# A change to a kernel

A Trainium2 kernel in raw Bass. Each change is traced through the code before it is run; then its result is given, and at the end why.

## The inputs

From the reference program:

~~~python
kernel_name = 'mk_lm_tower_d1_tok_ids1024_r4_c0cdb6'
~~~

The reference program's inputs, by name, type and shape:

~~~text
x: int32 [4, 1024]
L0_tok_coeff_weight: float32 [50257, 4]
L0_tok_base_embed_weight: float32 [4, 256]
L0_tok_lang_bias: float32 [4, 256]
L0_attn_Wv: float32 [256, 256]
L0_attn_bv: float32 [256]
L0_attn_Wo: float32 [256, 256]
L0_attn_bo: float32 [256]
L0_ffn_moe_router: float32 [256, 8]
L0_ffn_moe_w13: float32 [8, 256, 1024]
L0_ffn_moe_w2: float32 [8, 512, 256]
~~~

## The kernel

This version passes the check below. Parts that the changes do not touch are left out, as marked.

~~~python
import math
from contextlib import ExitStack
import concourse.bass as bass
from concourse import mybir
F32 = mybir.dt.float32
BF16 = mybir.dt.bfloat16
F16 = mybir.dt.float16
I32 = mybir.dt.int32
U32 = mybir.dt.uint32
ALU = mybir.AluOpType
ACT = mybir.ActivationFunctionType
X = mybir.AxisListType.X
ds = bass.ds
P = 128
NBATCH, S, D = 4, 1024, 256
T = NBATCH * S
NT = T // P
KT = S // P
H = 16
DK = D // H
NB = 4
NA = NB + 1
E, FF = 8, 512
PART = 32
NSPLIT = 6
HG = H // 4
XR0 = 64
XC0 = XR0 + NA
# ... lines 29 to 38 left out
DE = D + E
# ... lines 40 to 43 left out
WIDE, BUFS, RING = 3, 2, 4
EARLY = 3
GROUPS = NBATCH * HG
GITEMS = 4 * 2 * KT
GQUADS = GITEMS // 4
# ... lines 49 to 56 left out
class Carve:
    def __init__(self, room):
        self.room, self.at = room, 0
    def __call__(self, name, shape, dt=F32):
# ... lines 61 to 63 left out
        view = self.room[0:shape[0], self.at:self.at + words]
        self.at += -(-words // 8) * 8
        assert self.at <= self.room.shape[1], (name, self.at, self.room.shape)
# ... lines 67 to 76 left out
        self.eng, self.sem, self.n = eng, sem, 0
# ... lines 78 to 81 left out
def attention(g, ins, out, sem, tmp, early, late, initial):
    PS, w13, w2 = g.PS, ins["w13"], ins["w2"]
    wo_s = g.shared[:, EARLY * 4 * D + RING * WIDE * 512:].rearrange("p (c d) -> p c d", c=2)
    base_s, lb_s, cst_s = early("base_s", [NB, D]), early("lb_s", [NB, D]), early("cst_s", [NB, D])
    bt, bc, msum = g.bt_ext[:, 0:D], early("bc", [NB, D]), early("msum", [NB, 2])
    wvT_s, bc_bc = early("wvT_s", [P, 2, D]), early("bc_bc", [P, 2, NB, NB])
    m5T, bv_s = early("m5T", [P, 2, NA]), early("bv_s", [P, 2])
    rep, kmov, m5_rows = early("rep", [P, 2, PART]), early("kmov", [P, 2, H, PART]), early("m5_rows", [P, 2, PART])
# ... lines 90 to 96 stand in the diff
    tmax, csum, tvar, tseed = late("tmax", [P, KT]), late("csum", [P, KT]), late("tvar", [P, KT]), late("tseed", [P, KT], I32)
    trstd, tt = late("trstd", [P, KT]), late("tt", [P, KT])
    kq = late("kq", [QROWS, H])
    z_c, xa = xtok[:, :, XC0:XROWS], xtok[:, :, XR0:XC0]
# ... lines 101 to 107 stand in the diff
    ak_mm, ak_copied, xq_copied = sem("ak_mm"), sem("ak_copied"), sem("xq_copied")
    own_mm, own_read, krb_ready = sem("own_mm"), sem("own_read"), sem("krb_ready")
    consts_ready, heads_in = sem("consts_ready"), sem("heads_in")
# ... lines 111 to 114 left out
    assert tmp.at >= XBUF * XW
    qf = tmp("qf", [P, 2, S], BF16)
    bo_wide, m_blk = tmp("bo_wide", [P, 2, H]), tmp("m_blk", [P, 2, 2, 2, NJ, NB])
# ... lines 118 to 121 left out
    z, z_blk = tmp("z", [P, 2, 4, NJ // 2, NB]), tmp("z_blk", [P, 2, 2, P])
    h1s, xn, rows = tmp("h1s", [P, 2, 2, DE]), tmp("xn", [P, 2, D]), tmp("rows", [P, 2, 2, XW], I32)
# ... lines 124 to 145 left out
    tmp.at = max(tmp.at, EXPERTS_ROOM)
# ... lines 147 to 149 left out
    u_mm, u_read, u_step, qf_ready = sem("u_mm"), sem("u_read"), sem("u_step"), sem("qf_ready")
# ... lines 151 to 156 left out
    rank_mm, rank_read, pos_ready = sem("rank_mm"), sem("rank_read"), sem("pos_ready")
# ... lines 158 to 163 left out
    blk_ready, pair_mm, pair_copied = sem("blk_ready"), sem("pair_mm"), sem("pair_copied")
# ... lines 165 to 168 left out
    ACC, UB = 6, 7
# ... lines 170 to 173 left out
    for e in range(E):
        for c in range(2):
# ... lines 176 to 181 stand in the diff
        piece = w_raw[:, n % WB, :]
        return piece if n < W13 else piece.rearrange("p (c d) -> p c d", c=4)
    def pieces_of(grp):
        return range(BESIDE * grp // GROUPS, BESIDE * (grp + 1) // GROUPS)
# ... lines 186 to 192 stand in the diff
    def tile_of(grp, kk):
        return KT * (grp // HG) + 2 * (grp % HG) + kk
    def sync(sp):
        out_rows = out[0:T].rearrange("(t p) d -> p t d", p=P)
# ... lines 197 to 209 left out
        def weights_and_keys():
# ... lines 211 to 213 left out
            for n in range(NB):
# ... lines 215 to 220 left out
            sp.dma_start(g.woT_s[:, :, 0:D], ins["woT"].rearrange("(c p) e -> p c e", p=P)).then_inc(later_in, 16)
            sp.dma_start(wo_s, ins["wo"].rearrange("(c p) d -> p c d", p=P)).then_inc(wo_in, 16)
            sp.wait_ge(kr_ready, 2)
# ... lines 224 to 231 stand in the diff
            sp.wait_ge(heads_ready, 1)
            for b in range(1, NBATCH):
                sp.dma_start(g.xT[0:XR0, S * b:S * b + S], g.xT[0:XR0, 0:S]).then_inc(heads_in, 16)
        if initial:
            weights_and_keys()
        for grp in range(GROUPS):
            for n in pieces_of(grp):
                load(n)
            if grp == 0:
                if initial:
# ... lines 242 to 251 left out
        store_x(GROUPS - 2)
        store_h(GROUPS - 1)
# ... lines 254 to 260 stand in the diff
    def tensor(pe):
        def query_product(grp, half):
            n, b, hg = 2 * grp + half, grp // HG, grp % HG
            if n >= 1:
                pe.wait_ge(u_read, n)
            if initial and half == 0 and grp == 1:
                pe.wait_ge(pair_copied, KT // 2)
            if initial and half == 0 and hg == 0:
# ... lines 269 to 272 left out
            pe.matmul(PS[:, UB, :], g.krb[:, b % 2, P * hg:P * hg + P],
                      g.xq[:, S * b + 512 * half:S * b + 512 * half + 512], start=True, stop=True).then_inc(u_mm, 1)
        def scores(u):
            if u >= BUFS:
# ... lines 277 to 283 stand in the diff
                r, k0 = slice(32 * slot, 32 * slot + 32), S * (grp // HG) + P * kt
                last = pe.matmul(PS[:, WIDE * (u % BUFS) + i, :], g.ak[r, k0:k0 + P],
                                 qf[r, grp % 2, 512 * c:512 * c + 512], start=True, stop=True)
            last.then_inc(scores_ready, 1)
        def sums(quad):
            grp, kt, c, _ = place_of(4 * quad)
            if quad % GQUADS == 0 and grp >= 1:
                pe.wait_ge(acc_copied, grp)
            if initial and quad % (HG * GQUADS) == 0:
                pe.wait_ge(va_ready, grp // HG + 1)
            pe.wait_ge(exp_done, (4 * quad + 3) // WIDE + 1)
            for slot in range(4):
                last = pe.matmul(PS[32 * slot:32 * slot + 32, ACC, :], g.va[:, KT * (grp // HG) + kt, c, :],
                                 prob[:, (4 * quad + slot) % (RING * WIDE), :],
                                 start=kt == 0 and c == 0, stop=kt == KT - 1 and c == 1)
            last.then_inc(summed, 1)
        def fold(grp):
            pe.wait_ge(acc_copied, grp + 1)
            pe.wait_ge(u_read, min(2 * grp + 4, 2 * GROUPS))
            if grp >= 1:
# ... lines 304 to 310 stand in the diff
            batch = preparing(grp, 2)
            if batch is not None:
                pe.wait_ge(own_read, batch + 1)
            for i in range(4):
                last = pe.matmul(PS[:, UB, 64 * i:64 * i + 64], acc_s[:, P * i:P * i + P],
                                 g.fold_sel[:], start=True, stop=True)
            last.then_inc(folded, 1)
        def turn(grp):
            pe.wait_ge(fold_read, grp + 1)
            for kk in range(2):
                last = pe.transpose(PS[0:NR, UB, ZT + P * kk:ZT + P * kk + P],
                                    z[:, grp % 2, 2 * kk:2 * kk + 2].rearrange("p h j n -> p (h j n)"), g.ident[:])
            last.then_inc(z_turned, 1)
        def tile_rows(grp, kk):
            t = tile_of(grp, kk)
            if initial and grp == 0:
# ... lines 327 to 329 left out
            if initial and grp == HG:
# ... lines 331 to 335 left out
            pe.matmul(PS[:, UB, 0:DE], g.xT[0:XROWS, P * t:P * t + P], g.resid[:], start=True, stop=False)
            pe.matmul(PS[:, UB, 0:DE], z_blk[:, grp % 2, kk, :], g.pair[:, t % KT, :], start=False, stop=True).then_inc(h_mm, 1)
        def last_residuals():
            for kk in range(2):
                t = tile_of(LAST, kk)
                pe.matmul(PS[:, kk, 0:DE], g.xT[0:XROWS, P * t:P * t + P], g.resid[:], start=True, stop=False)
        def last_rows():
            pe.wait_ge(z_placed, LAST + 1)
            for kk in range(2):
                t = tile_of(LAST, kk)
                pe.matmul(PS[:, kk, 0:DE], z_blk[:, LAST % 2, kk, :], g.pair[:, t % KT, :], start=False, stop=True).then_inc(h_mm, 1)
# ... lines 347 to 352 left out
        def rank(grp):
            pe.wait_ge(chosen_ready, grp + 1)
            pe.wait_ge(u_read, min(2 * grp + 6, 2 * GROUPS))
            batch = preparing(grp + 1, 1)
            if batch is not None:
                pe.wait_ge(xT_copied, 2 * batch + 1)
            batch = preparing(grp + 1, 2)
            if batch is not None:
# ... lines 361 to 366 stand in the diff
        def pair_product(k):
# ... lines 368 to 375 stand in the diff
            last.then_inc(pair_mm, 1)
        def router_mean():
            pe.wait_ge(later_in, 64)
            pe.wait_ge(u_read, 2)
            for c in range(2):
                last = pe.matmul(PS[:, UB, 0:E], g.ones[:], g.rt_s[:, c, :], start=c == 0, stop=c == 1)
            last.then_inc(router_mm, 1)
        def router_products():
            pe.wait_ge(wo_in, 16)
            pe.wait_ge(router_copied, 1)
            for c in range(2):
                for k in range(2):
                    pe.matmul(PS[:, UB, 16 + E * c:16 + E * c + E], wo_s[:, k, P * c:P * c + P], rc[:, k, :],
                              start=k == 0, stop=k == 1)
            for k in range(2):
                last = pe.matmul(PS[0:NB, UB, 48:48 + E], g.bcT[:, k, :], rc[:, k, :], start=k == 0, stop=k == 1)
            last.then_inc(router_mm, 1)
        def bias_rows():
            pe.wait_ge(router_copied, 4)
            for c in range(2):
                pe.matmul(PS[0:H, UB, 64:64 + DE], g.m_rep[:, :, NB], g.woT_s[:, c, :], start=c == 0, stop=False)
            pe.matmul(PS[0:H, UB, 64:64 + D], g.ones[0:1, 0:H], g.bo_s[:], start=False, stop=False)
            for c in range(2):
                last = pe.matmul(PS[0:H, UB, 64 + D:64 + DE], bo_wide[:, c, :], rc[:, c, :], start=False, stop=c == 1)
            last.then_inc(router_mm, 1)
        def turn_tokens(batch, half, bank):
# ... lines 402 to 411 left out
        def own_scores(batch, bank):
            pe.wait_ge(xT_copied, 2 * batch + 2)
# ... lines 414 to 417 left out
        def weights_and_keys():
            pe.wait_ge(dve_out, BC)
            for c in range(2):
                last = pe.transpose(PS[:, 0, NB * c:NB * c + NB], bc[:, P * c:P * c + P], g.ident[0:NB, 0:NB])
            last.then_inc(pe_step, 1)
            pe.wait_ge(dve_out, BCT)
            pe.wait_ge(wv_in, 16)
            for c in range(2):
                for k in range(2):
                    last = pe.matmul(PS[:, 1, NB * c:NB * c + NB], wvT_s[:, k, P * c:P * c + P], g.bcT[:, k, :],
                                     start=k == 0, stop=k == 1)
            last.then_inc(pe_step, 1)
            pe.wait_ge(dve_out, PROD)
            for k in range(2):
                last = pe.matmul(PS[:, 3, 0:NB * NB], g.ones[:], bc_bc[:, k].rearrange("p m n -> p (m n)"),
                                 start=k == 0, stop=k == 1)
            last.then_inc(pe_step, 1)
            pe.wait_ge(dve_out, KMOV)
            for k in range(2):
                last = pe.matmul(PS[XR0:XC0, 4, :], m5T[:, k, :], kmov[:, k].rearrange("p h r -> p (h r)"),
                                 start=k == 0, stop=k == 1)
            last.then_inc(pe_step, 1)
            for k in range(2):
                last = pe.matmul(PS[0:PART, 6, :], m5_rows[:, k, :], kmov[:, k].rearrange("p h r -> p (h r)"),
                                 start=k == 0, stop=k == 1)
            last.then_inc(pe_step, 1)
            pe.wait_ge(dve_out, MMASK)
            for k in range(2):
# ... lines 446 to 451 stand in the diff
        def after(quad):
            grp, at = quad // GQUADS, quad % GQUADS
            if initial and grp == 0:
                if at == 0:
                    router_mean()
                if at == 1:
                    router_products()
                if at == 3:
                    bias_rows()
# ... lines 461 to 468 stand in the diff
                if at == f:
                    fold(grp - 1)
                if at == f + 1:
                    turn(grp - 1)
                if at in (f + 3, second):
                    tile_rows(grp - 1, int(at == second))
            if at in (f + 7, f + 9) and 1 <= grp < GROUPS - 1:
                query_product(grp + 1, int(at == f + 9))
            if at in (8, 10) and grp == 0:
                query_product(1, int(at == 10))
            ready = max(12, f + 10)
            if at == ready and preparing(grp, 1):
                pe.wait_ge(u_read, 2 * grp + 4)
                turn_tokens(preparing(grp, 1), 0, UB)
            if at == ready and preparing(grp, 2):
                pe.wait_ge(u_read, 2 * grp + 4)
                turn_keys(preparing(grp, 2), UB)
            if at == ready and initial and grp == GROUPS - HG:
                pe.wait_ge(u_read, 2 * grp + 4)
                worst_own()
            if at == (10 if grp == LAST else 14) and grp >= 1:
                rank(grp - 1)
            if at == 15 and preparing(grp, 1):
                pe.wait_ge(rank_read, grp)
                turn_tokens(preparing(grp, 1), 1, UB)
            if at == 15 and preparing(grp, 2):
                pe.wait_ge(rank_read, grp)
                own_scores(preparing(grp, 2), UB)
        def first_gap(grp):
            return next(at for at in (1, 2, 3) if gap_follows(GQUADS * grp + at))
        def gap_follows(quad):
# ... lines 500 to 512 stand in the diff
        quad, waiting = 0, None
        for u in range(UNITS):
# ... lines 515 to 542 left out
    def gpsimd(pool):
# ... lines 544 to 563 left out
        def constants():
# ... lines 565 to 580 left out
            step(pool.iota(g.iota_i[:, 0:ECOLS], [[0, ECOLS // 2], [2 * P, 2]], 2 * T, 2))
            step(pool.tensor_copy(g.spare_row[:], g.iota_i[:, 0:ECOLS]))
            step(pool.iota(g.pair_no[:], [[2 * P, NT], [1, 2]], 0, 2))
            step(pool.memset(g.blank[:], 4 * T))
            pool.sem_inc(consts_ready, 1)
        if initial:
# ... lines 587 to 595 left out
            gather(3)
            constants()
        pool.memset(z_blk[:], 0.0).then_inc(blk_zeroed, 1)
# ... lines 599 to 605 stand in the diff
            if initial and grp == GROUPS - HG:
                pool.wait_ge(krb_ready, NBATCH)
            for n in pieces_of(grp):
# ... lines 609 to 629 left out
    def scalar(act):
        token_units = {(GITEMS * HG * (batch - 1) + 4 * 12) // WIDE: batch for batch in range(1, NBATCH)} if initial else {}
        gap_units = {(GITEMS * (grp + 2) + 4 * 9) // WIDE: grp for grp in range(GROUPS - 2)}
# ... lines 633 to 635 left out
        def high(n):
            act.wait_ge(w_in[n % WB], 16 * (n // WB + 1))
            act.copy(pieces[n][1], raw(n)).then_inc(w_hi, 1)
        def exponents(batch):
            act.wait_ge(submax, batch + 1)
            act.activation(g.cw[:, KT * batch:KT * batch + KT], g.cw[:, KT * batch:KT * batch + KT], ACT.Exp).then_inc(exped, 1)
        def first_tokens():
# ... lines 643 to 648 stand in the diff
            act.wait_ge(ak_mm, 1)
            act.wait_ge(xq_set, 1)
            act.copy(g.xq[0:32, 0:S].rearrange("p (j r) -> p j r", j=NJ),
                     PS[0:32, 2, :].bitcast(BF16).rearrange("p (r j) -> p j r", j=NJ)).then_inc(xq_copied, 1)
            act.copy(g.ak[:, 0:S], PS[:, 2, :].bitcast(BF16)).then_inc(ak_copied, 1)
        if initial:
            first_tokens()
        for u in range(UNITS):
# ... lines 657 to 659 left out
            n, buf, at = len(unit_items(u)), WIDE * (u % BUFS), WIDE * (u % RING)
            act.activation(prob[:, at:at + n, :].rearrange("p n q -> p (n q)"),
# ... lines 662 to 676 left out
        act.copy(rows_h[:, LAST % 2, :, 0:D], xn[:]).then_inc(halved, 1)
# ... lines 678 to 681 left out
    def vector(dve):
        link = Chain(dve, dve_step)
        def query_features(grp, half):
            n = 2 * grp + half
            dve.wait_ge(u_mm, n + 1)
            dve.tensor_copy(u1[:], PS[:, UB, :]).then_inc(u_step, 1)
            dve.wait_ge(u_step, 2 * n + 1)
            dve.scalar_tensor_tensor(ures[:], u1[:], g.part_c[:, 0:1], PS[:, UB, :], ALU.mult, ALU.add).then_inc(u_read, 1)
            dve.wait_ge(u_read, n + 1)
            dve.tensor_copy(u2[:], ures[:]).then_inc(u_step, 1)
            dve.wait_ge(u_step, 2 * n + 2)
            if half == 0 and grp >= 2:
                dve.wait_ge(scores_ready, (GITEMS * (grp - 1) - 1) // WIDE + 1)
            dve.scalar_tensor_tensor(qf[:, grp % 2, 512 * half:512 * half + 512], u2[:], g.part_c[:, 1:2], ures[:],
                                     ALU.mult, ALU.add).then_inc(qf_ready, 1)
            dve.wait_ge(qf_ready, n + 1)
        def fold_out(grp):
            dve.wait_ge(folded, grp + 1)
            sums = PS[:, UB, 0:256].rearrange("p (i s r) -> p i s r", i=4, s=8)
            dve.reciprocal(rden[:], sums[:, :, :, NB]).then_inc(rden_step, 1)
# ... lines 702 to 716 left out
        def copy_rows(grp, kk):
# ... lines 718 to 720 left out
            dve.tensor_copy(h1s[:, grp % 2, kk, :], PS[:, kk if grp == LAST else UB, 0:DE]).then_inc(h_copied, 1)
        def choose(grp):
# ... lines 723 to 733 left out
            dve.tensor_tensor(chosen[:], picked[:, 0:2, :], picked[:, 2:4, :], ALU.add).then_inc(chosen_ready, 1)
# ... lines 735 to 783 left out
        def weigh(grp):
# ... lines 785 to 788 left out
            dve.scalar_tensor_tensor(w[:, :, 1], gap[:, grp % 2, 1, :], -1.0, w[:, :, 0], ALU.add, ALU.mult).then_inc(rows_ready, 1)
        def rank_read_out(grp):
# ... lines 791 to 794 left out
            dve.tensor_tensor(place[:].rearrange("p t e -> p (t e)"), PS[:, UB, TRI:TRI + 2 * E],
                              now.rearrange("p t e -> p (t e)"), ALU.add).then_inc(rank_read, 1)
# ... lines 797 to 810 left out
        def tiles_out():
# ... lines 812 to 828 left out
            dve.tensor_tensor(row[:], over[:], g.row_no[:], ALU.add).then_inc(row_ready, 1)
# ... lines 830 to 853 left out
        def tokens_shifted(batch):
            cw = g.cw[:, KT * batch:KT * batch + KT]
            dve.wait_ge(gathered[batch], 16 * KT)
            link(dve.tensor_reduce(tmax[:], cw, X, ALU.max))
            dve.tensor_tensor(cw, cw, tmax[:].unsqueeze(2).to_broadcast([P, KT, NB]), ALU.subtract).then_inc(submax, 1)
# ... lines 859 to 870 left out
        def tokens_normal(batch):
# ... lines 872 to 882 left out
            dve.tensor_tensor(xtok[:, :, XROWS:QROWS].rearrange("p t (n m) -> p t n m", n=NA),
                              xa.unsqueeze(3).to_broadcast([P, KT, NA, NA]),
                              xa.unsqueeze(2).to_broadcast([P, KT, NA, NA]), ALU.mult).then_inc(xtok_ready, 1)
        def tokens_split(batch):
# ... lines 887 to 895 left out
            dve.tensor_copy(ak_rep[:], ak_one[:].unsqueeze(2).to_broadcast([P, KT, 4, PART])).then_inc(ak_ready, 1)
        def tokens_out(batch, half):
            dve.wait_ge(xT_mm, 2 * batch + half + 1)
            dve.tensor_copy(g.xT[XR0:QROWS, S * batch + 512 * half:S * batch + 512 * half + 512],
                            PS[XR0:QROWS, UB, :]).then_inc(xT_copied, 1)
        def keys_out(batch):
            dve.wait_ge(ak_mm, batch + 1)
            dve.tensor_copy(g.ak[:, S * batch:S * batch + S], PS[:, UB, :].bitcast(BF16)).then_inc(ak_copied, 1)
            dve.tensor_copy(g.xq[0:32, S * batch:S * batch + S].rearrange("p (j r) -> p j r", j=NJ),
                            PS[0:32, UB, :].bitcast(BF16).rearrange("p (r j) -> p j r", j=NJ)).then_inc(xq_copied, 1)
# ... lines 906 to 910 left out
        def shift_rows(batch):
# ... lines 912 to 914 left out
            dve.tensor_scalar(g.krb[PART:PART + H, batch % 2, :], g.pat[:], shift_p[:, batch:batch + 1], None, ALU.mult).then_inc(krb_ready, 1)
        def worst_ready():
            dve.tensor_reduce(all_own[:], own[:, 2, :].unsqueeze(1), X, ALU.max).then_inc(all_ready, 1)
        def flag_out():
# ... lines 919 to 921 left out
            dve.tensor_scalar(g.flag[:], worst[:, 1:2], -1.0, 1.0, ALU.mult, ALU.add).then_inc(flag_set, 1)
        def weights_and_keys():
# ... lines 924 to 942 left out
            dve.memset(kq[XR0:QROWS, :], 0.0).then_inc(kr_ready, 1)
            dve.memset(rep[:], 0.0)
            dve.memset(m5_rows[:], 0.0)
            dve.wait_ge(pe_step, 1)
# ... lines 947 to 950 left out
            dve.memset(g.xq[:].bitcast(U32), ONE_PAIR).then_inc(xq_set, 1)
            dve.wait_ge(pe_step, 2)
# ... lines 953 to 955 left out
            link(dve.tensor_scalar(rep[:, :, 0:NSPLIT * NA].rearrange("p c (s n) -> p c s n", n=NA),
                                   m5T[:].unsqueeze(2).to_broadcast([P, 2, NSPLIT, NA]), 1.0 / DK ** 0.5, None, ALU.mult))
            dve.tensor_copy(m5_rows[:, :, 0:NSPLIT * NA].rearrange("p c (s n) -> p c s n", n=NA),
                            m5T[:].unsqueeze(2).to_broadcast([P, 2, NSPLIT, NA]))
            for c in range(2):
                last = dve.tensor_tensor(kmov[:, c], rep[:, c].unsqueeze(1).to_broadcast([P, H, PART]),
                                         head_mask[:, c].unsqueeze(2).to_broadcast([P, H, PART]), ALU.mult)
            give(last)
            for c in range(2):
                dve.tensor_tensor(mmask[:, c], m5T[:, c].unsqueeze(1).to_broadcast([P, H, NA]),
                                  head_mask[:, c].unsqueeze(2).to_broadcast([P, H, NA]), ALU.mult)
            link(dve.tensor_scalar(mod_i[:], mod_i[:], DK - 1, None, ALU.bitwise_and))
            give(dve.tensor_scalar(mod_sel[:], mod_i[:], 0.0, None, ALU.is_equal))
            dve.wait_ge(pe_step, 3)
            link(dve.tensor_scalar(g.vb[:], PS[:, 3, 0:NB * NB], 1.0 / D, None, ALU.mult))
            dve.memset(ak_one[:, :, NSPLIT * NA:PART], 0.0)
            dve.wait_ge(const_ready, 3)
            dve.tensor_copy(g.row_no[:], g.iota_p[:])
            link(dve.tensor_scalar(g.iota_p[:], g.iota_p[:], PART - 1, None, ALU.bitwise_and))
            link(dve.tensor_copy(g.part_r[:], g.iota_p[:]))
            for col, lowest in ((0, 3 * NA), (1, 5 * NA)):
                dve.tensor_scalar(g.part_c[:, col:col + 1], g.part_r[:], float(lowest), -1.0, ALU.is_ge, ALU.mult)
            dve.memset(g.pat[:], 0.0).then_inc(dve_step, 1)
            link.n += 1
            dve.wait_ge(dve_step, link.n)
            ones_at = g.pat[:].rearrange("p (h r) -> p h r", h=H)[:, :, 0:NSPLIT * NA]
            ones_at = ones_at.rearrange("p h (s n) -> p h s n", n=NA)[:, :, :, NB]
            dve.tensor_copy(ones_at, g.ident[0:H, 0:H].unsqueeze(2).to_broadcast([H, H, NSPLIT]))
# ... lines 984 to 1001 stand in the diff
            dve.wait_ge(pe_step, 6)
            dve.tensor_copy(g.m_rep[:].rearrange("p h n -> p (h n)"), PS[:, 5, 0:H * NA])
        def pair_blocks(k):
            for c in range(2):
                last = dve.tensor_tensor(m_blk[:, k % 2, c], g.m_rep[:, 2 * k:2 * k + 2, 0:NB].unsqueeze(2).to_broadcast([P, 2, NJ, NB]),
                                         g.j_mask[:, c].unsqueeze(1).unsqueeze(3).to_broadcast([P, 2, NJ, NB]), ALU.mult)
            last.then_inc(blk_ready, 1)
        def pair_out(k):
            dve.wait_ge(pair_mm, k + 1)
            dve.tensor_copy(g.pair[:, k, :], PS[:, UB, 0:DE]).then_inc(pair_copied, 1)
        def router_out():
            dve.wait_ge(later_in, 64)
            dve.wait_ge(router_mm, 1)
            dve.scalar_tensor_tensor(rc[:], PS[:, UB, 0:E].unsqueeze(1).to_broadcast([P, 2, E]), -1.0 / D, g.rt_s[:],
                                     ALU.mult, ALU.add).then_inc(router_copied, 1)
            dve.wait_ge(router_mm, 2)
            dve.tensor_copy(g.bt_ext[:, D:DE], PS[0:NB, UB, 48:48 + E]).then_inc(router_copied, 1)
            dve.tensor_copy(g.woT_s[:, :, D:DE], PS[:, UB, 16:16 + 2 * E].rearrange("p (c e) -> p c e", c=2)).then_inc(router_copied, 1)
            dve.tensor_copy(bo_wide[:], g.bo_col[:].unsqueeze(2).to_broadcast([P, 2, H])).then_inc(router_copied, 1)
            dve.wait_ge(router_mm, 3)
            dve.tensor_copy(g.resid[0:H, :], PS[0:H, UB, 64:64 + DE]).then_inc(router_copied, 1)
        def pairs_first():
            pair_blocks(0)
            pair_blocks(1)
            router_out()
# ... lines 1027 to 1037 stand in the diff
        query_features(0, 1)
        if initial:
            dve.scalar_tensor_tensor(g.krb[0:PART, 1, :], k2[:], g.part_c[0:PART, 1:2], kres[:], ALU.mult, ALU.add)
            dve.memset(g.resid[:], 0.0)
            pairs_first()
        for grp in range(GROUPS):
            if preparing(grp - 1, 1):
# ... lines 1045 to 1050 stand in the diff
                link(dve.tensor_copy(run[:, 0, 0, :], g.expert_base[:]))
            if grp >= 2:
                normalise(grp - 2)
# ... lines 1054 to 1075 left out
            if initial and grp == GROUPS - HG:
# ... lines 1077 to 1079 left out
            if grp + 1 < GROUPS:
                query_features(grp + 1, 0)
            if grp >= 1:
# ... lines 1083 to 1090 stand in the diff
                rank_read_out(grp - 1)
                places_out(grp - 1)
                normalise(grp - 1)
# ... lines 1094 to 1100 left out
            if initial and grp == GROUPS - HG:
# ... lines 1102 to 1105 left out
            dve.tensor_scalar(acc_s[:], PS[:, ACC, :], TINY, None, ALU.add).then_inc(acc_copied, 1)
# ... lines 1107 to 1125 left out
    return sync, gpsimd, lows_left, vector, scalar, tensor
def row_maxima(g, sem, tmp):
    PS = g.PS
# ... lines 1129 to 1136 stand in the diff
    def sync(sp):
# ... lines 1138 to 1146 stand in the diff
        dve.memset(xTr[:], 0.0).then_inc(zeroed, 1)
        dve.memset(u_s[:], 0.0).then_inc(zeroed, 1)
        dve.wait_ge(zeroed, 2)
        with dve.Fori(0, NBATCH) as b:
            with dve.Fori(0, KT) as q:
                t = b * KT + q
                dve.wait_ge(u_mm, t + FREE)
                dve.tensor_copy(xtile[XR0:XC0, 0, :], g.xT[XR0:XC0, ds(t * P, P)]).then_inc(tile_in, 1)
# ... lines 1155 to 1166 left out
        link = Chain(dve, taken)
        for n in range(2):
            for k in range(3):
                dve.tensor_copy(g.krb[32 * k + 32:32 * k + 32 + H, n, :], g.pat[:])
        for n in range(8):
            dve.wait_ge(turned, n + 1)
            shift = PS[0:H, n, :]
            spread = g.xq[:, S * (n // 2):S * (n // 2) + S].rearrange("p (j r) -> p r j", j=NJ)[:, 32 * (n % 2):32 * (n % 2) + 32, :]
# ... lines 1175 to 1180 left out
            link(dve.tensor_copy(spread[96:96 + H], rest[:, 1].rearrange("p (r j) -> p r j", j=NJ)))
    def tensor(pe):
# ... lines 1183 to 1196 stand in the diff
                for h in range(H):
                    m = 2 + 2 * (h % 2)
# ... lines 1199 to 1209 left out
def experts(g, out, sem, tmp, lows_left):
    PS = g.PS
# ... lines 1212 to 1259 left out
    def gpsimd(pool):
        def gather(j):
            pool.indirect_dma_start(xs_w[:, j % XBUF, :], None, g.xrows,
                                    bass.IndirectOffsetOnAxis(g.idx_tok[:, j:j + 1].bitcast(U32), 0),
                                    bounds_check=T - 1, oob_is_err=False).then_inc(xs_in[j % XBUF], 16)
# ... lines 1265 to 1269 left out
        def scatter(m, apart):
# ... lines 1271 to 1276 left out
            pool.indirect_dma_start(out, bass.IndirectOffsetOnAxis(g.idx_tok[:, m:m + 1].bitcast(U32), 0),
                                    y_s[:, m % XBUF, :], None, bounds_check=T + 2 * P - 1, oob_is_err=True,
                                    compute_op=ALU.add).then_inc(y_out[m % 2], 16)
# ... lines 1280 to 1347 left out
    def scalar(act):
# ... lines 1349 to 1352 left out
        def copy_y(k, j):
            act.wait_ge(y_mm, j + 1)
            act.wait_ge(y_free, j + 2)
            act.copy(y_s[:, k, :], PS[:, YB[k % 2], 0:D]).then_inc(y_copied, 1)
# ... lines 1357 to 1359 left out
        def body(i, last):
            for k in range(XBUF):
# ... lines 1362 to 1365 left out
                elif k == 0:
                    act.wait_ge(hid_turned, 1)
                    act.copy(hidT[:, XBUF - 1, 0:4, :], PS[:, HTB, :].rearrange("p (c r) -> p c r", c=4)).then_inc(hi_ready, 1)
        steps(act, body)
    def vector(dve):
        def hidden(k, j, round_):
            pair = xs_w[:, k, D:XW].bitcast(F32)
            dve.wait_ge(xT_in[k], 16 * round_ + 16)
            dve.tensor_scalar(weight[:, k % 2:k % 2 + 1], g.second[:, ds(j, 1) if not isinstance(j, int) else slice(j, j + 1)],
                              pair[:, 1:2], pair[:, 0:1], ALU.mult, ALU.add).then_inc(weighed, 1)
# ... lines 1376 to 1396 left out
def tower(nc, ins, out):
    with ExitStack() as whole:
        def held(name, shape, dt=F32):
            return whole.enter_context(nc.sbuf_tensor(name, shape, dt))
        made = {}
        def sem(name):
            if name not in made:
                made[name] = whole.enter_context(nc.semaphore(name))
            return made[name]
# ... lines 1406 to 1412 stand in the diff
        g.identb = held("identb", [P, P], BF16)
        g.fold_sel = held("fold_sel", [P, 64])
        g.tri_b, g.ones_b = held("tri_b", [P, P], BF16), held("ones_b", [P, P], BF16)
        g.ones = held("ones", [P, P])
        g.iota_i, g.iota_r = held("iota_i", [P, P], I32), held("iota_r", [P, P])
        g.spare_row, g.blank = held("spare_row", [P, ECOLS]), held("blank", [P, P], I32)
        g.pair_no, g.expert_base = held("pair_no", [P, NT, 2], I32), held("expert_base", [P, E])
        g.iota_p = held("iota_p", [P, 1], I32)
        g.part_r, g.part_c, g.row_no = held("part_r", [P, 1]), held("part_c", [P, 2]), held("row_no", [P, 1])
        g.flag, g.more, g.warm = held("flag", [1, 1], I32), held("more", [1, 1], I32), held("warm", [1, 1])
        g.idx_tok, g.second = held("idx_tok", [P, ECOLS], I32), held("second", [P, ECOLS])
        g.tile_expert = held("tile_expert", [1, ECOLS + 1], I32)
        g.iota_e = g.iota_r[:, 0:E]
        g.shared = held("shared", [P, EARLY * 4 * D + RING * WIDE * 512 + 2 * D])
# ... lines 1427 to 1436 stand in the diff
        w13_room = held("w13_p", [P, E, 4 * FF])
        g.w13_p = w13_room[:].rearrange("p e f -> p (e f)").bitcast(BF16).rearrange("p (e w c f) -> p w c e f", e=E, w=2, c=2)
        g.w2_p = g.shared[:, 0:E * 4 * D].bitcast(BF16).rearrange("p (e w c d) -> p w c e d", w=2, c=4, e=E)
        room = held("room", [P, ROOM])
        met = sem("met")
        early = w13_room[:, 0:E - 1].rearrange("p e f -> p (e f)")
# ... lines 1443 to 1451 left out
        sp_a, pool_a, lows_a, dve_a, act_a, pe_a = attention(g, ins, out, sem, Carve(room[:]), Carve(early), Carve(late), True)
# ... lines 1453 to 1455 left out
        sp_b, pool_b, lows_b, dve_b, act_b, pe_b = attention(g, ins, out, sem_again, Carve(room[:]), Carve(early), Carve(late), False)
# ... lines 1457 to 1460 left out
        def again(eng, run, *programs):
            run(eng)
            needed = eng.value_load(g.flag[0:1, 0:1], min_val=0, max_val=1)
            with eng.If(needed > 0):
                for n, program in enumerate(programs):
                    meet(eng, n + 1)
                    if program is not None:
                        program(eng)
# ... lines 1469 to 1471 left out
        with nc.Block() as block:
            @block.sync
            def _(sp):
                again(sp, both(sp_a, sp_e), None, sp_r, both(sp_b, sp_f))
            @block.gpsimd
            def _(pool):
                again(pool, both(pool_a, pool_e), clear, None, both(pool_b, pool_f))
            @block.vector
            def _(dve):
                again(dve, both(dve_a, dve_e), None, dve_r, both(dve_b, dve_f))
            @block.scalar
            def _(act):
                again(act, both(act_a, act_e), None, None, both(act_b, act_f))
            @block.tensor
            def _(pe):
# ... lines 1487 to 1516 left out
~~~

## The check

Each version is built for the chip and then run in the instruction-level simulator with its race detector on. The run must end, and the outputs must be finite and agree with the reference within bounds. A version can fail by a data race, a semaphore race, a deadlock, NaN or inf, wrong values, a read of memory that it has not written, or a refusal by the build. The simulator fills memory that was never written with NaN and refuses most reads of bytes that still belong to an earlier tile.

## Change 1, to the kernel above

~~~diff
--- before.py
+++ after.py
@@ -90,7 +90,7 @@
     k1, k2, kres = early("k1", [PART, H * PART], BF16), early("k2", [PART, H * PART], BF16), early("kres", [PART, H * PART])
     head_i, head_mask, mmask = early("head_i", [P, 2, H], I32), early("head_mask", [P, 2, H]), early("mmask", [P, 2, H, NA])
     mod_i, mod_sel, tri_f = early("mod_i", [P, P], I32), early("mod_sel", [P, P]), early("tri_f", [P, P])
-    kn, kr = early("kn", [XC0, NA, H]), early("kr", [XC0, H * PART])
+    kn = early("kn", [XC0, NA, H])
     xtok = late("xtok", [P, KT, QROWS])
     ak_one, ak_rep = late("ak_one", [P, KT, PART], BF16), late("ak_rep", [P, KT, 4, PART], BF16)
     quad, a_res = late("quad", [P, KT, NB, NB]), late("a_res", [P, 2, KT, NA])
@@ -101,7 +101,8 @@
     pool_step = sem("a_pool_step")
     x_in, small_in, wv_in, later_in = sem("x_in"), sem("small_in"), sem("wv_in"), sem("later_in")
     const_ready, gathered = sem("const_ready"), [sem(f"gathered{b}") for b in range(NBATCH)]
-    kr_ready, kq_in, kr_copied, kr_saved = sem("kr_ready"), sem("kq_in"), sem("kr_copied"), sem("kr_saved")
+    kr_ready, kq_in, kr_copied, k_halved = sem("kr_ready"), sem("kq_in"), sem("kr_copied"), sem("k_halved")
+    kres_ready = sem("kres_ready")
     dve_out, pe_step, va_zeroed, xq_set = sem("w_dve_out"), sem("w_pe_step"), sem("va_zeroed"), sem("xq_set")
     submax, exped, xtok_ready, va_ready = sem("submax"), sem("exped"), sem("xtok_ready"), sem("va_ready")
     ak_ready, xT_mm, xT_copied = sem("ak_ready"), sem("xT_mm"), sem("xT_copied")
@@ -176,6 +177,7 @@
             pieces.append((w13[e, P * c:P * c + P, :], g.w13_p[:, 0, c, e, :], g.w13_p[:, 1, c, e, :]))
     for e in range(E):
         pieces.append((w2[e].rearrange("(c p) d -> p c d", p=P), g.w2_p[:, 0, :, e, :], g.w2_p[:, 1, :, e, :]))
+    PAIRS = {(1, 0): 4, (2, 1): 5, (3, 12): 6, (3, 13): 7}
     W13 = 2 * E
     BESIDE = W13 + EARLY
     def raw(n):
@@ -186,7 +188,7 @@
     def unit_items(u):
         return range(WIDE * u, min(WIDE * u + WIDE, ITEMS))
     def place_of(item):
-        return item // GITEMS, item % GITEMS // 8, item % 8 // 4, item % 4
+        return item // GITEMS, item % (GITEMS // 2) // 4, item % GITEMS // (GITEMS // 2), item % 4
     def preparing(grp, step):
         batch = grp // HG + 1
         return batch if initial and grp % HG == step and batch < NBATCH else None
@@ -224,8 +226,6 @@
             for n in range(NA):
                 sp.dma_start(kq[XROWS + NA * n:XROWS + NA * n + NA, :],
                              kn[XR0:XC0, n, :]).then_inc(kq_in, 16)
-            sp.wait_ge(kr_copied, 1)
-            sp.dma_start(g.kr_rows, kr[XR0:XC0, :]).then_inc(kr_saved, 16)
             sp.wait_ge(router_copied, 3)
             sp.dma_start(g.resid[XC0:XROWS, :], g.bt_ext[:]).then_inc(ex_in, 16)
         def heads_of_batches():
@@ -254,7 +254,6 @@
         store_x(GROUPS - 1)
         if initial:
             sp.wait_ge(heads_in, 16 * (NBATCH - 1))
-            sp.wait_ge(kr_saved, 16)
         for k in range(2):
             sp.wait_ge(h_stored[k], 16 * (GROUPS // 2))
             sp.wait_ge(x_stored[k], 16 * (GROUPS // 2))
@@ -277,7 +276,7 @@
                 pe.wait_ge(exp_done, u - BUFS + 1)
             for i, item in enumerate(unit_items(u)):
                 grp, kt, c, slot = place_of(item)
-                if item % GITEMS in (0, 4):
+                if item % (GITEMS // 2) == 0:
                     pe.wait_ge(qf_ready, 2 * grp + 1 + c)
                 if initial and item % (HG * GITEMS) == 0:
                     pe.wait_ge(ak_copied, grp // HG + 1)
@@ -304,7 +303,8 @@
                 pe.wait_ge(rank_read, grp)
             if initial and grp == 0:
                 pe.wait_ge(consts_ready, 1)
-                pe.wait_ge(pair_copied, KT)
+            if initial and grp in (0, 1):
+                pe.wait_ge(pair_copied, 5 + grp)
             batch = preparing(grp, 1)
             if batch is not None:
                 pe.wait_ge(xT_copied, 2 * batch + 2)
@@ -361,6 +361,8 @@
                 pe.wait_ge(xq_copied, batch + 1)
             if initial and grp + 1 == GROUPS - HG:
                 pe.wait_ge(flag_set, 1)
+            if initial and grp == 2:
+                pe.wait_ge(pair_copied, KT)
             pick = chosen[:].rearrange("p t e -> p (t e)")
             pe.matmul(PS[:, UB, TRI:TRI + 2 * E], g.tri_b[:], pick, start=True, stop=True)
             pe.matmul(PS[:, UB, TOT:TOT + 2 * E], g.ones_b[:], pick, start=True, stop=True).then_inc(rank_mm, 1)
@@ -368,8 +370,12 @@
             pe.wait_ge(blk_ready, k + 1)
             if k >= 1:
                 pe.wait_ge(pair_copied, k)
-            if k == KT // 2:
+            if k == 4:
                 pe.wait_ge(u_read, 4)
+            if k == 5:
+                pe.wait_ge(xT_copied, 4)
+            if k == 6:
+                pe.wait_ge(u_read, 10)
             for c in range(2):
                 last = pe.matmul(PS[:, UB, 0:DE], m_blk[:, k % 2, c].rearrange("p h j n -> p (h j n)"),
                                  g.woT_s[:, c, :], start=c == 0, stop=c == 1)
@@ -446,6 +452,10 @@
                 last = pe.matmul(PS[:, 5, 0:H * NA], mod_sel[:], mmask[:, k].rearrange("p h n -> p (h n)"),
                                  start=k == 0, stop=k == 1)
             last.then_inc(pe_step, 1)
+        def again(n, bank):
+            for _ in range(n):
+                pe.matmul(PS[:, bank, :], kmov[:, 0, 0:4].rearrange("p h r -> p (h r)"),
+                          kmov[:, 1].rearrange("p h r -> p (h r)"), start=True, stop=True)
         def worst_own():
             pe.wait_ge(all_ready, 1)
             pe.transpose(PS[0:1, UB, 0:H], all_own[:], g.ident[0:H, 0:H]).then_inc(all_mm, 1)
@@ -461,8 +471,8 @@
                     pe.wait_ge(router_copied, 5)
                 if at in (4, 5, 6, 7):
                     pair_product(at - 4)
-                if at in (11, 12, 13, 14):
-                    pair_product(at - 7)
+            if initial and (grp, at) in PAIRS:
+                pair_product(PAIRS[grp, at])
             f = first_gap(grp)
             second = f + 4 if grp == LAST else f + 6
             if grp >= 1:
@@ -500,13 +510,18 @@
             return quad % 3 == 2
         if initial:
             weights_and_keys()
+            again(3, UB)
             turn_tokens(0, 0, 0)
             turn_tokens(0, 1, 1)
+            again(1, UB)
             turn_keys(0, 2)
             pe.wait_ge(kq_in, 16 * NA)
             pe.wait_ge(kr_copied, 1)
             own_scores(0, 4)
+            again(1, UB)
         query_product(0, 0)
+        if initial:
+            again(1, 3)
         query_product(0, 1)
         for u in range(BUFS - 1):
             scores(u)
@@ -599,7 +614,6 @@
         pool.wait_ge(blank_in, 16 * (TROWS // P))
         if initial:
             pool.wait_ge(qf_ready, 1)
-            pool.wait_ge(kr_saved, 16)
         for grp in range(GROUPS):
             if preparing(grp, 2) is not None:
                 values(preparing(grp, 2))
@@ -643,6 +657,13 @@
             act.wait_ge(dve_out, BC)
             act.activation(g.warm[0:1, 0:1], g.ident[0:1, 0:1], ACT.Exp)
             exponents(0)
+            act.wait_ge(pe_step, 4)
+            act.copy(kn[XR0:XC0], PS[XR0:XC0, 4, :].rearrange("p (h r) -> p r h", h=H)[:, 0:NA]).then_inc(kr_ready, 1)
+            act.copy(g.kr, PS[XR0:XC0, 4, :]).then_inc(kr_copied, 1)
+            act.wait_ge(pe_step, 5)
+            act.copy(k1[:], PS[0:PART, 6, :]).then_inc(k_halved, 1)
+            act.wait_ge(kres_ready, 1)
+            act.copy(k2[:], kres[:]).then_inc(k_halved, 1)
             for half in range(2):
                 act.wait_ge(xT_mm, half + 1)
                 act.copy(g.xT[XR0:QROWS, 512 * half:512 * half + 512], PS[XR0:QROWS, half, :]).then_inc(xT_copied, 1)
@@ -984,18 +1005,14 @@
             for c in range(2):
                 dve.tensor_copy(g.j_mask[:, c].rearrange("p (q j) -> p q j", q=2),
                                 head_mask[:, c].rearrange("p (j q) -> p q j", q=2))
-            dve.wait_ge(pe_step, 4)
-            dve.tensor_copy(kn[XR0:XC0], PS[XR0:XC0, 4, :].rearrange("p (h r) -> p r h", h=H)[:, 0:NA]).then_inc(kr_ready, 1)
             tokens_shifted(0)
-            dve.tensor_copy(kr[XR0:XC0, :], PS[XR0:XC0, 4, :]).then_inc(kr_copied, 1)
             tokens_varied(0)
             tokens_normal(0)
+            dve.wait_ge(k_halved, 1)
+            dve.scalar_tensor_tensor(kres[:], k1[:], g.part_c[0:PART, 0:1], PS[0:PART, 6, :], ALU.mult, ALU.add).then_inc(kres_ready, 1)
             tokens_split(0)
-            dve.wait_ge(pe_step, 5)
-            k_rows = PS[0:PART, 6, :]
-            link(dve.tensor_copy(k1[:], k_rows))
-            link(dve.scalar_tensor_tensor(kres[:], k1[:], g.part_c[0:PART, 0:1], k_rows, ALU.mult, ALU.add))
-            link(dve.tensor_copy(k2[:], kres[:]))
+            dve.wait_ge(kres_ready, 1)
+            dve.wait_ge(k_halved, 2)
             dve.scalar_tensor_tensor(g.krb[0:PART, 0, :], k2[:], g.part_c[0:PART, 1:2], kres[:], ALU.mult, ALU.add)
             own_top(0, 4)
             shift_rows(0)
@@ -1027,11 +1044,10 @@
             for k in range(KT // 2):
                 pair_out(k)
                 pair_blocks(k + 2)
-        def pairs_last():
-            for k in range(KT // 2, KT):
-                pair_out(k)
-                if k + 2 < KT:
-                    pair_blocks(k + 2)
+        def pair_after(k):
+            pair_out(k)
+            if k + 2 < KT:
+                pair_blocks(k + 2)
         if initial:
             weights_and_keys()
         query_features(0, 0)
@@ -1045,6 +1061,8 @@
                 tokens_out(preparing(grp - 1, 1), 1)
             if preparing(grp - 1, 2):
                 own_top(preparing(grp - 1, 2), UB)
+            if initial and grp in (1, 2):
+                pair_after(3 + grp)
             if grp == (1 if initial else 0):
                 if initial:
                     dve.wait_ge(consts_ready, 1)
@@ -1083,8 +1101,9 @@
                 choose(grp - 1)
             if grp + 1 < GROUPS:
                 query_features(grp + 1, 1)
-            if initial and grp == 0:
-                pairs_last()
+            if initial and grp == 3:
+                pair_after(6)
+                pair_after(7)
             if grp >= 2:
                 weigh(grp - 2)
             if grp == LAST:
@@ -1129,8 +1148,6 @@
     xTr, xtile = tmp("xTr", [P, T]), tmp("xtile", [XROWS, 2, P])
     part, rest = tmp("rm_part", [H, 2, 512], BF16), tmp("rm_rest", [H, 2, 512])
     u_s, rmax = tmp("u_s", [P, HG, 4, P]), tmp("rmax", [P, NT, H])
-    kr = tmp("rm_kr", [XC0, H * PART])
-    kr_back = sem("rm_kr_back")
     zeroed, replicated, u_mm, u_copied = sem("rm_zeroed"), sem("rm_replicated"), sem("rm_u_mm"), sem("rm_u_copied")
     tile_in, scored, maxed, negated = sem("rm_tile_in"), sem("rm_scored"), sem("rm_maxed"), sem("rm_negated")
     turned, taken = sem("rm_turned"), sem("rm_taken")
@@ -1138,9 +1155,7 @@
         sp.wait_ge(zeroed, 2)
         for k in range(4):
             sp.dma_start(xTr[32 * k:32 * k + NA, :], g.xT[XR0:XC0, 0:T]).then_inc(replicated, 16)
-        sp.dma_start(kr[XR0:XC0, :], g.kr_rows).then_inc(kr_back, 16)
         sp.wait_ge(replicated, 64)
-        sp.wait_ge(kr_back, 16)
     def vector(dve):
         dve.sem_inc(u_copied, FREE)
         dve.sem_inc(maxed, FREE)
@@ -1183,14 +1198,13 @@
         pe.sem_inc(u_mm, FREE)
         pe.sem_inc(scored, FREE)
         pe.wait_ge(replicated, 64)
-        pe.wait_ge(kr_back, 16)
         with pe.Fori(0, NBATCH) as b:
             with pe.Fori(0, KT) as q:
                 t = b * KT + q
                 pe.wait_ge(tile_in, t + 1)
                 pe.wait_ge(u_copied, t + FREE)
                 for k in range(HG):
-                    last = pe.matmul(PS[:, 0, P * k:P * k + P], kr[XR0:XC0, P * k:P * k + P], xtile[XR0:XC0, 0, :],
+                    last = pe.matmul(PS[:, 0, P * k:P * k + P], g.kr[:, P * k:P * k + P], xtile[XR0:XC0, 0, :],
                                      start=True, stop=True)
                 last.then_inc(u_mm, 1)
                 pe.wait_ge(u_copied, t + 1 + FREE)
@@ -1406,7 +1420,6 @@
         g = Parts()
         g.PS = whole.enter_context(nc.psum_tensor("PS", [P, 8, 512], F32))
         g.xrows = nc.dram_tensor("xrows", (T, XW), I32, kind="Internal").ap()
-        g.kr_rows = nc.dram_tensor("kr_rows", (NA, H * PART), F32, kind="Internal").ap()
         g.slots = nc.dram_tensor("slots", (TROWS * P, 1), I32, kind="Internal").ap()
         g.table = g.slots.rearrange("(a b) o -> a (b o)", b=P)
         g.ident = held("ident", [P, P])
@@ -1427,10 +1440,12 @@
         g.ring = g.shared[:, EARLY * 4 * D:EARLY * 4 * D + RING * WIDE * 512]
         g.pair, g.resid = held("pair", [P, KT, DE]), held("resid", [XROWS, DE])
         g.xT = held("xT", [QROWS, T])
-        g.woT_s, g.bt_ext, g.bcT = held("woT_s", [P, 2, DE]), held("bt_ext", [NB, DE]), held("bcT", [P, 2, NB])
+        few = held("few", [P, H * PART // 2 + DE])
+        g.kr = few[XR0:XC0, 0:H * PART]
+        g.woT_s, g.bt_ext, g.bcT = held("woT_s", [P, 2, DE]), few[0:NB, H * PART // 2:], held("bcT", [P, 2, NB])
         g.rt_s, g.bo_col, g.bo_s = held("rt_s", [P, 2, E]), held("bo_col_s", [P, 2]), held("bo_s", [1, D])
         g.m_rep, g.j_mask = held("m_rep", [P, H, NA]), held("j_mask", [P, 2, NJ])
-        g.krb, g.pat, g.xq = held("krb", [P, 2, H * PART], BF16), held("pat", [H, H * PART], BF16), held("xq", [P, T], BF16)
+        g.krb, g.pat, g.xq = held("krb", [P, 2, H * PART], BF16), few[0:H, 0:H * PART // 2].bitcast(BF16), held("xq", [P, T], BF16)
         g.ak = held("ak", [P, T], BF16)
         g.va = held("va", [P, NT, 2, PART])
         g.xi, g.cw, g.vb = held("xi", [P, NT], I32), held("cw", [P, NT, NB]), held("vb", [P, NB * NB])
~~~

### Trace

1. The diff in order:
   - `kr` leaves the early carve.
   - `kr_saved` goes; `k_halved` and `kres_ready` come.
   - `PAIRS` is new.
   - `place_of` makes c the outer loop of a group, and the `qf_ready` test follows it.
   - Sync and gpsimd lose the `g.kr_rows` store and its waits.
   - `fold`, `rank` and `pair_product` get new `pair_copied`, `xT_copied` and `u_read` waits.
   - `again` adds filler matmuls into banks 7 and 3.
   - ScalarE takes over the `kn`, `g.kr`, `k1` and `k2` copies from VectorE.
   - `pairs_last` splits into `pair_after` calls in groups 1, 2 and 3.
   - `row_maxima` reads `g.kr`.
   - `few` [128, 520] holds `g.kr`, `bt_ext` and `pat`.

2. Overlap inside `few`. H*PART = 512 and DE = 264, so a row is 256+264 = 520 words. `pat` is partitions 0..15, words 0..255 (512 bf16). `bt_ext` is partitions 0..3, words 256..519, which is 264 wide. `g.kr` is partitions 64..68, words 0..511. The three are disjoint. The bytes are 2080 per partition against 1056+1024 = 2080 before, and two carve entries disappear, so space does not grow. Every printed use is a view itself, or a slice or `[:]` of one, which is valid.

3. Who writes `g.kr` before `row_maxima` reads it? `act.copy(g.kr, PS[XR0:XC0, 4, :]).then_inc(kr_copied, 1)` does, and the tensor queue runs `pe.wait_ge(kr_copied, 1)` before `own_scores(0, 4)`. The buffer is held for the whole kernel, outside `w13_room`, and no printed line rewrites those partitions. Both matmul operands start at partition 64 with 5 rows, as a row tile requires. Closed.

4. Bank 4 and `kr_ready`. ScalarE waits `pe_step` 4, then reads bank 4 twice. The next writer of bank 4 is `own_scores(0, 4)`, behind `kr_copied` 1. `kr_ready` now has one VectorE increment (the `kq` memset) and one ScalarE increment. The printed wait is `sp.wait_ge(kr_ready, 2)`, the sum of both, so neither can stand in for the other. Lines around it are left out, but no printed wait uses 1.

5. The split of the key rows. ScalarE waits `pe_step` 5, copies `k1` and sets `k_halved` to 1. VectorE waits 1, reads `k1` and bank 6, and sets `kres_ready` to 1. ScalarE waits that, writes `k2` and sets `k_halved` to 2. VectorE waits both before `g.krb[0:PART, 0, :]`. The two reads of bank 6 never overlap, since the VectorE one follows `k_halved` 1; the Trainium skill's PSUM page counts two readers of one bank and quadrant as a collision, so this matters. The next bank 6 writer is `sums`, reached only through krb, qf, scores and exp.

6. Can that exchange cycle? ScalarE first runs `exponents(0)`, which needs `submax` 1 from `tokens_shifted(0)`; VectorE waits on nothing from ScalarE before that. VectorE runs `tokens_normal(0)` and then waits `k_halved` 1, which needs only `pe_step` 5. The tensor queue reaches steps 4 and 5 on KMOV, given earlier by VectorE. ScalarE's `xT` copies wait behind `kres_ready`, and VectorE reaches that without `xT`. No cycle.

7. Removed VectorE waits on `pe_step` 4 and 5: could VectorE now overwrite something that products 4 to 6 read? They read `m5T`, `kmov`, `m5_rows`, `mod_sel` and `mmask`, and no later printed VectorE line writes these. `pe_step` 6 is still awaited before bank 5 is read.

8. `again`. Operands: `kmov[:, 0, 0:4]` gives 128 columns, `kmov[:, 1]` gives 512, output 128x512 fp32, one bank. Both c halves of `kmov` were written before KMOV, which the queue awaited. Bank 7 has no earlier reader, and `query_product(0, 0)` restarts it with `start=True` on the same in-order queue. Bank 3 was read for `g.vb` by VectorE, before the krb write in its order; the wait in `query_product(0, 0)` is in left-out lines, but `own_scores` and the `kq_in` chain sit earlier. `kr_copied` already orders `g.vb`: ScalarE gives it behind `submax` 1, which VectorE gives after `g.vb`. `turn_tokens(0, ..)` also depends on `xT_mm` inputs from `tokens_normal(0)`, which VectorE runs after `g.vb`. `scores(1)` takes bank 3 later in any case.

9. Does a late `again(1, 3)` read `kmov` after expert weights overwrite it? Gpsimd waits for `qf_ready` 1, which `query_product(0, 0)` allows before this filler. The early carve puts `kmov` at about words 1664..2687 of `w13_room`. Piece 0 covers words 0..511 (high) and 1024..1535 (low), missing it. Piece 1 belongs to group 1 (19*1//16 = 1), and Sync loads it only behind `router_copied` 3, which needs `router_products`, run on the same queue after the filler. Not reached.

10. `place_of`. GITEMS = 64. Item 0 gives kt 0, c 0; item 31 gives kt 7, c 0; item 32 gives kt 0, c 1; item 63 gives kt 7, c 1. `start` fires only at quad 0 of a group and `stop` only at quad 15. `item % 32 == 0` waits `qf_ready` 2*grp+1 at item 0 and 2*grp+2 at item 32, each before its half is read. The reuse wait in `query_features` counts whole groups, so it still covers both halves.

11. Bank 7 turns in groups 0 and 1. `first_gap` is 1, 3, 2 for groups 1, 2, 3 (quads 17, 35 and 50 have remainder 2). Group 0 has pairs 0..3 at 4..7, then queries at 8 and 10. Pair 4 at (1, 0) waits `u_read` 4 and `pair_copied` 4. Block 4 exists, because `pairs_first` makes blocks 0..5. VectorE meets `pair_after(4)` at the head of group 1; `fold(0)` at (1, 1) waits `pair_copied` 5. Matched.

12. Group 2. The last bank 7 use of group 1 is `turn_tokens(1, 1, UB)` at 15. Pair 5 at (2, 1) waits `xT_copied` 4, given by `tokens_out(1, 1)` at the head of VectorE's group 2, just before `pair_after(5)`. `fold(1)` at (2, 3) waits `pair_copied` 6. Quads 32 and 33 need only `acc_copied` 2 and queries finished in group 1, so VectorE waiting for pair 5 blocks nothing there.

13. Group 3. Queries (4, 0) and (4, 1) fall at 9 and 11. Pair 6 at 12 waits `u_read` 10, exactly query n = 9. Would a gap of 3 put that query at 12, after the pair, and hang? The gap is 2, since 50 % 3 == 2. Blocks 6 and 7 came from `pair_after(4)` and `pair_after(5)`. VectorE runs `choose(2)`, query half 1, `pair_after(6)`, `pair_after(7)`, and `rank(2)` at 14 waits `pair_copied` 8.

14. Readers of `g.pair`. `tile_rows(g)` uses 2*(g%4)+kk: groups 0 and 1 use 0..3; group 2 uses 4 and 5, behind `fold(1)`'s wait of 6; group 3 uses 6 and 7 in group 4, behind `rank(2)`'s wait of 8. `m_blk` slots are rewritten only after the matching `pair_mm`. Some `tmp` carve lines are left out, but the printed carve only advances.

15. No fault was found. The riskiest new access is pair 6 in bank 7 at (3, 12), closed by `pe.wait_ge(u_read, 10)` with the query at 11. Next is the filler in bank 3, closed by queue order and step 8. The forecast is a pass, with residual doubt in left-out lines.

Verdict before the run: it passes the check (chance of passing: 86 in 100).

### Result

The version passed the check. It also gave the right result on a Trainium2 chip.

## Why change 1 passed

A near version failed with a data race:

~~~text
PsumBankConflict: PSUM bank conflict (core 0): DVE READ(PS) and the earlier PE WRITE(PS) both use PSUM bank 7, partitions 0-31, and nothing orders them: the earlier instruction is PE instruction #644 and engine DVE is only synchronized with PE instructions through #632.
Prior Instruction I-13077 :  PE Matmult out=[dt.float32@PS_set+3888:[[4096, 128], [1, 16]]] in=[dt.bfloat16@room_set+13264:[[22000, 128], [1, 16]], dt.bfloat16@ones_b_set:[[128, 128], [1, 128]]] start_tensor_calc=True stop_tensor_calc=True tile_size=(128, 128) tile_position=(0, 0)  update:S[rank_mm]++1
[cut]
~~~

From that version to this one:

~~~diff
--- before.py
+++ after.py
@@ -306,6 +306,4 @@
             if initial and grp in (0, 1):
                 pe.wait_ge(pair_copied, 5 + grp)
-            if initial and grp == 3:
-                pe.wait_ge(pair_copied, KT)
             batch = preparing(grp, 1)
             if batch is not None:
@@ -364,4 +362,6 @@
             if initial and grp + 1 == GROUPS - HG:
                 pe.wait_ge(flag_set, 1)
+            if initial and grp == 2:
+                pe.wait_ge(pair_copied, KT)
             pick = chosen[:].rearrange("p t e -> p (t e)")
             pe.matmul(PS[:, UB, TRI:TRI + 2 * E], g.tri_b[:], pick, start=True, stop=True)
~~~

The tightest place is bank 7 at the end of group 3. `PAIRS` puts pair 7 at quad 13. `rank(2)` follows at quad 14 on the same bank. VectorE reads the pair with `dve.tensor_copy(g.pair[:, k, :], PS[:, UB, 0:DE])`. The older waits in `rank(2)` do not cover that read: `chosen_ready` 3 comes from `choose(2)` and `u_read` 10 from query 9, both before `pair_after(6)` and `pair_after(7)` on VectorE. The added `pe.wait_ge(pair_copied, KT)`, value 8, does.

The near version had that wait only in `fold(3)`, which runs in group 4. Its message names the `ones_b` matmul that updates `rank_mm`. Its output offset 3888 less 7*512 = 3584 is column 304 of bank 7, 16 columns wide. The VectorE instruction is not named. It is likely `pair_out(7)`, and the rank likely `rank(2)`. The read covers columns 0 to 263, so the columns are disjoint and the bank still conflicts.

The deciding rule is the PSUM page's: two engines must not access one bank and quadrant at once, whichever bytes they touch. The message reports the same thing. The moved wait also orders the later `tile_rows(3)` reads of pairs 6 and 7.

The trace in hindsight. The forecast was right. Step 13 decided it: `rank(2)` at 14 waits for `pair_copied` 8 after VectorE's two pair reads. Step 15 ranked pair 6 and the bank 3 filler above it, although the near run failed at a rank matmul. Step 8 leaned on left-out lines; printed lines close it, since `own_scores` waits for `xT_copied` 2 and ScalarE makes those copies only after `kres_ready`, which VectorE gives after `g.vb`. Step 9 rests on unprinted load lines. The pass supports that step without proving it.

To carry over. When work is moved to a new slot on a shared PSUM bank, check that the next TensorE write there, even to other columns, waits for the other engine's read of the moved result. A wait placed in a later user of the bank does not cover it.
